# A change to a kernel

A Trainium2 kernel in raw Bass. Each change is traced through the code before it is run; then its result is given, and at the end why.

## The inputs

From the reference program:

~~~python
kernel_name = 'mk_xattn_ffn_d1_seqx_r4_8e6f6d'
~~~

The reference program's inputs, by name, type and shape:

~~~text
x: float32 [2, 1024, 256]
ctx_1024: float32 [2, 77, 256]
L0_xattn_W: float32 [256, 256]
L0_xattn_b: float32 [256]
L0_ffn_wf: float32 [256, 256]
L0_ffn_uf: float32 [256, 256]
L0_ffn_bf: float32 [256]
L0_ffn_wi: float32 [256, 256]
L0_ffn_ui: float32 [256, 256]
L0_ffn_bi: float32 [256]
L0_ffn_wc: float32 [256, 256]
L0_ffn_uc: float32 [256, 256]
L0_ffn_bc: float32 [256]
L0_ffn_wo: float32 [256, 256]
L0_ffn_uo: float32 [256, 256]
L0_ffn_bo: float32 [256]
L0_ffn_in_c: float32 [256]
~~~

## The kernel

This version passes the check below. Parts that the changes do not touch are left out, as marked.

~~~python
from contextlib import ExitStack
import concourse.bass as bass
from concourse import mybir
F32 = mybir.dt.float32
F32R = mybir.dt.float32r
ALU = mybir.AluOpType
ACT = mybir.ActivationFunctionType
AX = mybir.AxisListType
P = 128
STEPS, ROWS, D = 2, 1024, 256
KEYS = 77
KC = D // P
GROUPS = 2
SLAB = ROWS // GROUPS
TILES = SLAB // P
SLABS = GROUPS * STEPS
EPS = 1e-5
GATES = 3
HEAD = 3
RING = 4
V_GATE, V_ATTN, V_C0, V_COUNT = 0, GATES * KC, GATES * KC + KC, GATES * KC + 2 * KC
def build(nc, x, xT, ctx_w, wT, uT, vecs, bo, out):
    with ExitStack() as ctx:
        def sb(name, shape, dt=F32):
            return ctx.enter_context(nc.sbuf_tensor(name, shape, dt))
        def psum(name):
            return ctx.enter_context(nc.psum_tensor(name, [P, 512], F32))
        def sem(name):
            return ctx.enter_context(nc.semaphore(name))
        X = sb("X", [P, SLABS, TILES, D])
        XT = sb("XT", [P, 2, KC, SLAB])
        CW = sb("CW", [P, KC, D + STEPS * KEYS])
        W = sb("W", [P, KC, HEAD + 1, D])
        U = sb("U", [P, KC, HEAD + 1, D])
        W_hi = sb("W_hi", [P, KC, HEAD + 1, D], F32R)
        W_lo = sb("W_lo", [P, KC, HEAD + 1, D], F32R)
        U_hi = sb("U_hi", [P, KC, HEAD + 1, D], F32R)
        U_lo = sb("U_lo", [P, KC, HEAD + 1, D], F32R)
        vec = sb("vec", [P, V_COUNT])
        bo_all = sb("bo_all", [P, D])
        ident = sb("ident", [P, P])
        mean_w = sb("mean_w", [P, P])
        neg_half = sb("neg_half", [P, TILES])
        T_T = sb("T_T", [P, KC, STEPS * KEYS])
        Tc_T = sb("Tc_T", [P, KC, STEPS * KEYS])
        T_rows = sb("T_rows", [KEYS, STEPS, D])
        bias0 = sb("bias0", [P, GATES * KC])
        bias1 = sb("bias1", [P, GATES * KC])
        bias_u = sb("bias_u", [P, GATES * KC])
        st1 = sb("st1", [P, SLABS, TILES, 6])
        mv1 = sb("mv1", [P, SLABS, TILES, 2])
        ve1 = sb("ve1", [P, SLABS, TILES])
        rstd1 = sb("rstd1", [P, SLABS, TILES])
# ... lines 54 to 57 left out
        row_max = sb("row_max", [P, SLABS, TILES])
        exp_bias = sb("exp_bias", [P, SLABS, TILES])
        row_sum = sb("row_sum", [P, SLABS, TILES])
        row_rec = sb("row_rec", [P, SLABS, TILES])
        probs = sb("probs", [P, SLABS, TILES, KEYS])
        probs_n = sb("probs_n", [P, SLABS, TILES, KEYS])
        probs_T = sb("probs_T", [KEYS, 2, SLAB])
        H = sb("H", [P, 2, TILES, D])
        HT_hi = sb("HT_hi", [P, SLABS, KC, SLAB], F32R)
        HT_lo = sb("HT_lo", [P, SLABS, KC, SLAB], F32R)
        gate = sb("gate", [P, GATES, KC, SLAB])
        keep = sb("keep", [P, KC, SLAB])
        add = sb("add", [P, KC, SLAB])
        C = sb("C", [P, 2, KC, SLAB])
        C_hi = sb("C_hi", [P, 2, KC, SLAB], F32R)
        C_lo = sb("C_lo", [P, 2, KC, SLAB], F32R)
        head = sb("head", [P, TILES, STEPS, D])
        warm = sb("warm", [P, 1])
        idle = sb("idle", [P, P], mybir.dt.bfloat16)
        p_scores = psum("p_scores")
        p_probsT = psum("p_probsT")
        p_slab = [psum(f"p_slab{k}") for k in range(2)]
        p_ring = [psum(f"p_ring{k}") for k in range(RING)]
        p_head_c = [p_scores, p_probsT, *p_slab]
        def p_score(s):
            return p_ring[3] if s == 1 else p_scores
        def p_turn(s, a):
            return p_ring[2] if (s, a) == (0, 2) else p_probsT
        def p_att(s):
            return p_ring[2:4] if s == 1 else p_slab
        def parts(s):
            return ((0, 2), (2, TILES)) if s == 0 else ((0, TILES),)
        l_cw, l_vec, l_bo, l_w, l_u, l_wo, l_uo = (
            sem(n) for n in ("l_cw", "l_vec", "l_bo", "l_w", "l_u", "l_wo", "l_uo"))
        l_x = [sem(f"l_x{s}") for s in range(SLABS)]
        l_xT = [sem(f"l_xT{s}") for s in range(SLABS)]
        stored = [sem(f"stored{j}") for j in range(TILES)]
        s_warm = sem("s_warm")
        s_zero = sem("s_zero")
# ... lines 97 to 103 left out
        s_head_lo = sem("s_head_lo")
        s_uhi = sem("s_uhi")
        s_ulo = sem("s_ulo")
        s_tps = sem("s_tps")
        s_tT = sem("s_tT")
        s_tmean = sem("s_tmean")
        s_trows = sem("s_trows")
        s_tc = sem("s_tc")
        s_trc = sem("s_trc")
        s_bps = sem("s_bps")
        s_bu = sem("s_bu")
        s_bias = sem("s_bias")
        s_st1, s_mv1, s_ve1, s_rstd1 = (sem(n) for n in ("s_st1", "s_mv1", "s_ve1", "s_rstd1"))
        s_scores = sem("s_scores")
        s_max = sem("s_max")
        s_ebias = sem("s_ebias")
        s_exp = sem("s_exp")
# ... lines 121 to 123 left out
        s_pTc = sem("s_pTc")
        s_att = sem("s_att")
        s_x1 = sem("s_x1")
        s_st2, s_mv2, s_ve2, s_rstd2 = (sem(n) for n in ("s_st2", "s_mv2", "s_ve2", "s_rstd2"))
        s_h = sem("s_h")
        s_hT = sem("s_hT")
        s_hhi = sem("s_hhi")
        s_hlo = sem("s_hlo")
# ... lines 132 to 145 left out
        def taken(n):
            return n + 1 - TILES * sum(first["head", g] < n for g in range(GROUPS))
        def gate_of(i):
            return i // GATES, i % GATES
        block = ctx.enter_context(nc.Block())
        @block.sync
        def _(sp):
            sp.dma_start(CW[:], ctx_w).then_inc(l_cw, 16)
            sp.dma_start(vec[:], vecs).then_inc(l_vec, 16)
            def load_slab(s):
                if s >= 2:
                    sp.wait_ge(s_scores, s - 1)
                sp.dma_start(XT[:, s % 2], xT[:, s]).then_inc(l_xT[s], 16)
                g, t = s // STEPS, s % STEPS
                rows = x[t, g * SLAB:(g + 1) * SLAB, :].rearrange("(p j) d -> p j d", j=TILES)
                sp.dma_start(X[:, s], rows).then_inc(l_x[s], 16)
            load_slab(0)
            sp.dma_start(U[:, :, 0:GATES], uT[:, :, 0:GATES]).then_inc(l_u, 16)
            load_slab(1)
            sp.dma_start(W[:, :, 0:GATES], wT[:, :, 0:GATES]).then_inc(l_w, 16)
            load_slab(2)
            sp.dma_start(U[:, :, HEAD], uT[:, :, HEAD]).then_inc(l_uo, 16)
            sp.dma_start(W[:, :, HEAD], wT[:, :, HEAD]).then_inc(l_wo, 16)
            sp.dma_start(bo_all[:], bo.to_broadcast([P, D])).then_inc(l_bo, 16)
            load_slab(3)
            for g in range(GROUPS):
                for j in range(TILES):
                    sp.wait_ge(s_y[j % 2], g * TILES // 2 + j // 2 + 1)
                    rows = out[:, g * SLAB:(g + 1) * SLAB, :].rearrange("t (p j) d -> p j t d", j=TILES)
                    sp.dma_start(rows[:, j], X[:, STEPS * g:STEPS * (g + 1), j]).then_inc(stored[j], 16)
            for j in range(TILES):
                sp.wait_ge(stored[j], 16 * GROUPS)
        @block.gpsimd
        def _(pool):
            nc.gpsimd.memset(ident[:], 0.0).then_inc(s_zero, 1)
            pool.wait_ge(s_zero, 1)
            nc.gpsimd.affine_select(out=ident[:], in_=ident[:], compare_op=ALU.not_equal, fill=1.0, base=0,
                                    pattern=[[-1, P]], channel_multiplier=1).then_inc(s_ident, 1)
            nc.gpsimd.memset(neg_half[:], -0.5).then_inc(s_half, 1)
            pool.wait_ge(s_half, 1)
            def deviation1(s):
                pool.wait_ge(s_mv1, TILES * (s + 1))
                nc.gpsimd.tensor_scalar(ve1[:, s], mv1[:, s, :, 1], EPS, 1.0, ALU.add, ALU.mult).then_inc(s_ve1, 1)
                pool.wait_ge(s_ve1, s + 1)
                nc.gpsimd.tensor_tensor(rstd1[:, s], ve1[:, s], neg_half[:], ALU.pow).then_inc(s_rstd1, 1)
            def deviation2(s):
                for a, b in parts(s):
                    pool.wait_ge(s_mv2, TILES * s + b)
                    nc.gpsimd.tensor_scalar(ve2[:, s, a:b], mv2[:, s, a:b, 1], EPS, 1.0, ALU.add,
                                            ALU.mult).then_inc(s_ve2, b - a)
                    pool.wait_ge(s_ve2, TILES * s + b)
                    nc.gpsimd.tensor_tensor(rstd2[:, s, a:b], ve2[:, s, a:b], neg_half[:, a:b],
                                            ALU.pow).then_inc(s_rstd2, b - a)
            def lo(w_lo, w, w_hi, ready, count, done):
                pool.wait_ge(ready, count)
                nc.gpsimd.tensor_tensor(w_lo, w, w_hi.bitcast(F32), ALU.subtract).then_inc(done, 1)
            def w_lo(k):
                lo(W_lo[:, k, 0:GATES], W[:, k, 0:GATES], W_hi[:, k, 0:GATES], s_whi, k + 1, s_wlo)
            def u_lo(k):
                lo(U_lo[:, k, 0:GATES], U[:, k, 0:GATES], U_hi[:, k, 0:GATES], s_uhi, k + 1, s_ulo)
            def output(g, j):
                pool.wait_ge(s_tanh, TILES * g + j + 1)
                x1 = X[:, STEPS * g:STEPS * (g + 1), j]
                nc.gpsimd.tensor_tensor(x1, head[:, j], x1, ALU.add).then_inc(s_y[j % 2], 1)
            deviation1(0)
            deviation1(1)
            w_lo(0)
            deviation2(0)
            w_lo(1)
            deviation1(2)
            u_lo(0)
            deviation2(1)
            u_lo(1)
            deviation1(3)
            deviation2(2)
            lo(W_lo[:, :, HEAD], W[:, :, HEAD], W_hi[:, :, HEAD], s_head_hi, 1, s_head_lo)
            lo(U_lo[:, :, HEAD], U[:, :, HEAD], U_hi[:, :, HEAD], s_head_hi, 2, s_head_lo)
            deviation2(3)
            for g in range(GROUPS):
                for j in range(0, TILES, 2):
                    output(g, j)
        @block.scalar
        def _(act):
            act.wait_ge(s_warm, 1)
            nc.scalar.activation(warm[:], warm[:], ACT.Exp).then_inc(s_warm, 1)
            def exponentials(s):
                act.wait_ge(s_ebias, s + 1)
                for j in range(TILES):
                    e = nc.scalar.activation(probs[:, s, j], p_score(s)[:, j * KEYS:(j + 1) * KEYS], ACT.Exp,
                                             bias=exp_bias[:, s, j:j + 1], scale=rstd1[:, s, j:j + 1],
                                             accum_out=row_sum[:, s, j:j + 1])
                    e.then_inc(s_exp, 1)
            def probs_T_copy(s):
                if s >= 2:
                    act.wait_ge(s_att, 2 * (s - 1))
                for a, b in parts(s):
                    act.wait_ge(s_pT, TILES * s + b)
                    nc.scalar.copy(probs_T[:, s % 2, a * P:b * P], p_turn(s, a)[0:KEYS, a * P:b * P]).then_inc(s_pTc, b - a)
            def h_hi(s):
                for k in range(KC):
                    act.wait_ge(s_hT, KC * s + k + 1)
                    nc.scalar.copy(HT_hi[:, s, k], p_slab[k][:]).then_inc(s_hhi, 1)
            def gate_tanh(g, t, i):
                n = first["gates", g, t] + i
                oc, q = gate_of(i)
                act.wait_ge(s_ring, n + 1)
                if (t, i) == (0, 0):
                    act.wait_ge(s_bias, 4)
                if (g, t) != (0, 0):
                    act.wait_ge(s_keep, 4 * g + 2 * t + oc - 1)
                    act.wait_ge(s_add, 4 * g + 2 * t + oc - 1)
                bias = (bias0, bias1)[t]
                c = q * KC + oc
                nc.scalar.activation(gate[:, q, oc], p_ring[n % RING][:], ACT.Tanh, bias=bias[:, c:c + 1],
                                     scale=1.0 if q == 2 else 0.5).then_inc(s_act, 1)
# ... lines 261 to 270 left out
            def w_hi(k):
                act.wait_ge(l_w, 16)
                nc.scalar.copy(W_hi[:, k, 0:GATES], W[:, k, 0:GATES]).then_inc(s_whi, 1)
            def u_hi(k):
                act.wait_ge(l_u, 16)
                nc.scalar.copy(U_hi[:, k, 0:GATES], U[:, k, 0:GATES]).then_inc(s_uhi, 1)
            act.wait_ge(s_trows, 1)
            nc.scalar.copy(T_rows[:], p_slab[0][0:KEYS, :].rearrange("p (t d) -> p t d", t=STEPS)).then_inc(s_trc, 1)
            exponentials(0)
            u_hi(0)
            probs_T_copy(0)
            u_hi(1)
            w_hi(0)
            w_hi(1)
            exponentials(1)
            h_hi(0)
            probs_T_copy(1)
            gate_tanh(0, 0, 0)
            gate_tanh(0, 0, 1)
            exponentials(2)
            gate_tanh(0, 0, 2)
# ... lines 292 to 330 left out
        def _(dve):
            nc.vector.memset(idle[:].bitcast(F32), 0.0).then_inc(s_idle, 1)
            nc.vector.memset(warm[:], 0.0).then_inc(s_warm, 1)
            nc.vector.memset(mean_w[:], 1.0 / D).then_inc(s_mean, 1)
            def centre_t():
                dve.wait_ge(s_tmean, 1)
                for oc in range(KC):
                    nc.vector.tensor_tensor(Tc_T[:, oc], T_T[:, oc], p_probsT[:, 0:STEPS * KEYS],
                                            ALU.subtract).then_inc(s_tc, 1)
            def stats1(s):
                dve.wait_ge(l_x[s], 16)
                for j in range(TILES):
                    if (s, j) == (0, TILES - 1):
                        centre_t()
                    nc.vector.bn_stats(st1[:, s, j], X[:, s, j]).then_inc(s_st1, 1)
                for j in range(TILES):
                    dve.wait_ge(s_st1, TILES * s + j + 1)
                    nc.vector.bn_aggr(mv1[:, s, j], st1[:, s, j]).then_inc(s_mv1, 1)
            def score_max(s):
                dve.wait_ge(s_scores, s + 1)
                nc.vector.tensor_reduce(row_max[:, s], p_score(s)[:, 0:TILES * KEYS].rearrange("p (j k) -> p j k", j=TILES),
                                        AX.X, ALU.max).then_inc(s_max, 1)
                dve.wait_ge(s_max, s + 1)
                dve.wait_ge(s_rstd1, s + 1)
                nc.vector.scalar_tensor_tensor(exp_bias[:, s], row_max[:, s], -1.0, rstd1[:, s], ALU.mult,
                                               ALU.mult).then_inc(s_ebias, 1)
            def normalise(s):
                for a, b in parts(s):
                    dve.wait_ge(s_exp, TILES * s + b)
                    nc.vector.reciprocal(row_rec[:, s, a:b], row_sum[:, s, a:b]).then_inc(s_rec, b - a)
                    dve.wait_ge(s_rec, TILES * s + b)
                    rec = row_rec[:, s, a:b].unsqueeze(2).to_broadcast([P, b - a, KEYS])
                    nc.vector.tensor_tensor(probs_n[:, s, a:b], probs[:, s, a:b], rec, ALU.mult).then_inc(s_pn, b - a)
            def stats2(s, tiles):
                for j in tiles:
                    dve.wait_ge(s_st2, TILES * s + j + 1)
                    nc.vector.bn_aggr(mv2[:, s, j], st2[:, s, j]).then_inc(s_mv2, 1)
            def residual(s):
                for i in range(2):
# ... lines 370 to 375 left out
                    for j in tiles:
                        nc.vector.bn_stats(st2[:, s, j], X[:, s, j]).then_inc(s_st2, 1)
                    if (s, i) == (0, 0):
                        stats2(s, tiles)
                stats2(s, range(2 if s == 0 else 0, TILES))
            def layernorm(s):
                if s >= 2:
                    dve.wait_ge(s_hT, KC * (s - 1))
                for a, b in parts(s):
                    dve.wait_ge(s_rstd2, TILES * s + b)
                    for j in range(a, b):
                        nc.vector.tensor_scalar(H[:, s % 2, j], X[:, s, j], mv2[:, s, j, 0:1], rstd2[:, s, j:j + 1],
                                                ALU.subtract, ALU.mult).then_inc(s_h, 1)
            def h_lo(s):
                for k in range(KC):
                    dve.wait_ge(s_hhi, KC * s + k + 1)
                    nc.vector.tensor_tensor(HT_lo[:, s, k], p_slab[k][:], HT_hi[:, s, k].bitcast(F32),
                                            ALU.subtract).then_inc(s_hlo, 1)
            def state(g, t, oc):
                n = first["gates", g, t] + GATES * oc
                done = 4 * g + 2 * t + oc
                dve.wait_ge(s_act, taken(n))
                if done >= 2:
                    dve.wait_ge(s_c, done - 1)
                if t == 0:
                    nc.vector.tensor_scalar(keep[:, oc], gate[:, 0, oc], 1.0, vec[:, V_C0 + oc:V_C0 + oc + 1],
                                            ALU.add, ALU.mult).then_inc(s_keep, 1)
                else:
                    nc.vector.scalar_tensor_tensor(keep[:, oc], gate[:, 0, oc], 1.0, C[:, 0, oc],
                                                   ALU.add, ALU.mult).then_inc(s_keep, 1)
                dve.wait_ge(s_act, taken(n + GATES - 1))
                nc.vector.scalar_tensor_tensor(add[:, oc], gate[:, 1, oc], 1.0, gate[:, 2, oc],
                                               ALU.add, ALU.mult).then_inc(s_add, 1)
                dve.wait_ge(s_keep, done + 1)
                dve.wait_ge(s_add, done + 1)
                if g == 1:
                    dve.wait_ge(s_clo, 2 * t + oc + 1)
                nc.vector.scalar_tensor_tensor(C[:, t, oc], keep[:, oc], (1.0, 0.5)[t], add[:, oc],
                                               ALU.mult, ALU.add).then_inc(s_c, 1)
# ... lines 415 to 428 left out
            def head_sum(g, j):
                dve.wait_ge(s_hc, TILES * g + j + 1)
                dve.wait_ge(s_hb, TILES * g + j + 1)
                c = p_head_c[j][:, 0:D].unsqueeze(1).to_broadcast([P, STEPS, D])
                nc.vector.tensor_tensor(head[:, j], head[:, j], c, ALU.add).then_inc(s_pre, 1)
            def output(g, j):
                dve.wait_ge(s_tanh, TILES * g + j + 1)
                x1 = X[:, STEPS * g:STEPS * (g + 1), j]
                nc.vector.tensor_tensor(x1, head[:, j], x1, ALU.add).then_inc(s_y[j % 2], 1)
            dve.wait_ge(s_tps, 1)
            dve.wait_ge(l_vec, 16)
            for oc in range(KC):
                nc.vector.tensor_scalar(T_T[:, oc], p_scores[:, oc * 256:oc * 256 + STEPS * KEYS],
                                        vec[:, V_ATTN + oc:V_ATTN + oc + 1], None, ALU.add).then_inc(s_tT, 1)
            stats1(0)
            score_max(0)
            normalise(0)
# ... lines 446 to 499 left out
        @block.tensor
        def _(pe):
            mm = nc.tensor.matmul
            def scores(s):
                t = s % STEPS
                pe.wait_ge(l_xT[s], 16)
                pe.wait_ge(s_tc, KC)
                if s >= 2:
                    pe.wait_ge(s_exp, TILES * (2 * s - 3))
                for j in range(TILES):
                    for k in range(KC):
                        last = mm(p_score(s)[:, j * KEYS:(j + 1) * KEYS], XT[:, s % 2, k, j * P:(j + 1) * P],
                                  Tc_T[:, k, t * KEYS:(t + 1) * KEYS], start=(k == 0), stop=(k == KC - 1))
                last.then_inc(s_scores, 1)
            def probs_turn(s):
                for a, b in parts(s):
                    pe.wait_ge(s_pn, TILES * s + b)
                    if s >= 1:
                        pe.wait_ge(s_pTc, TILES * s)
                    for j in range(a, b):
                        last = nc.tensor.transpose(p_turn(s, a)[0:KEYS, j * P:(j + 1) * P], probs_n[:, s, j], ident[:])
                    last.then_inc(s_pT, b - a)
            def attend(s):
                if s == 0:
                    pe.wait_ge(s_trc, 1)
                if s == 1:
                    pe.wait_ge(s_exp, 2 * TILES)
                if s >= 2:
                    pe.wait_ge(s_hlo, KC * s)
                for j in range(TILES):
                    if j % 2 == 0:
                        pe.wait_ge(s_pTc, TILES * s + (2 if (s, j) == (0, 0) else TILES))
                    a = mm(p_att(s)[j // 2][:, (j % 2) * D:(j % 2 + 1) * D], probs_T[:, s % 2, j * P:(j + 1) * P],
                           T_rows[:, s % STEPS], start=True, stop=True)
                    if j % 2:
                        a.then_inc(s_att, 1)
            def h_turn(s):
                pe.wait_ge(s_h, TILES * (s + 1))
                if s == 1:
                    pe.wait_ge(s_hlo, KC)
                for k in range(KC):
                    for j in range(TILES):
                        last = nc.tensor.transpose(p_slab[k][:, j * P:(j + 1) * P], H[:, s % 2, j, k * P:(k + 1) * P],
                                                   ident[:])
                    last.then_inc(s_hT, 1)
            def split3(k):
                return ((0, 0), (0, 1), (1, 0))
            def wait_bank(n):
                for g in range(GROUPS):
                    if 0 <= n - RING - first["head", g] < TILES:
                        pe.wait_ge(s_hb, TILES * g + n - RING - first["head", g] + 1)
                        return
                if n >= RING:
                    pe.wait_ge(s_act, taken(n - RING))
            def gate_w(g, t, i):
                oc, q = gate_of(i)
                n = first["gates", g, t] + i
                s = STEPS * g + t
                if n == 0:
                    pe.wait_ge(s_wlo, KC)
                if n == 1:
                    pe.wait_ge(s_bu, 1)
                if n in (2, 3):
                    pe.wait_ge(s_x1, 4)
                wait_bank(n)
                for k in range(KC):
                    pe.wait_ge(s_hlo, KC * s + k + 1)
                    for a, b in split3(k):
                        last = mm(p_ring[n % RING][:], (W_hi, W_lo)[a][:, k, q, oc * P:(oc + 1) * P],
                                  (HT_hi, HT_lo)[b][:, s, k], start=(k == 0 and a == b),
                                  stop=(t == 0 and k == KC - 1 and a == 1))
                if t == 0:
                    last.then_inc(s_ring, 1)
            def gate_u(g, i):
                oc, q = gate_of(i)
                n = first["gates", g, 1] + i
                if g == 0 and i == 0:
                    pe.wait_ge(s_ulo, KC)
                for k in range(KC):
                    if i == 0:
                        pe.wait_ge(s_clo, 4 * g + k + 1)
                    for a, b in split3(k):
                        last = mm(p_ring[n % RING][:], (U_hi, U_lo)[a][:, k, q, oc * P:(oc + 1) * P],
                                  (C_hi, C_lo)[b][:, 0, k], start=False, stop=(k == KC - 1 and a == 1))
                last.then_inc(s_ring, 1)
            def head_w(g, j):
# ... lines 586 to 589 left out
                for t in range(STEPS):
                    for k in range(KC):
                        for a, b in split3(k):
                            last = mm(p_ring[n % RING][:, t * D:(t + 1) * D],
                                      (HT_hi, HT_lo)[a][:, STEPS * g + t, k, j * P:(j + 1) * P],
                                      (W_hi, W_lo)[b][:, k, HEAD], start=(k == 0 and a == b),
                                      stop=(k == KC - 1 and a == 1))
                last.then_inc(s_ring, 1)
            def head_c_part(g, j):
                if g == 0:
                    pe.wait_ge(*((s_exp, TILES * SLABS), (s_pTc, TILES * SLABS), (s_hlo, KC * SLABS), (s_hlo, KC * SLABS))[j])
                else:
                    pe.wait_ge(s_pre, j + 1)
                for k in range(KC):
                    if j == 0:
                        pe.wait_ge(s_clo, 4 * g + 2 + k + 1)
                    for a, b in split3(k):
                        last = mm(p_head_c[j][:, 0:D], (C_hi, C_lo)[a][:, 1, k, j * P:(j + 1) * P],
                                  (U_hi, U_lo)[b][:, k, HEAD], start=(k == 0 and a == b),
                                  stop=(k == KC - 1 and a == 1))
                last.then_inc(s_hc, 1)
            def keep_warm(n):
                for _ in range(n):
                    mm(p_ring[0][:, 0:P], idle[:], idle[:], start=True, stop=True)
            def u_c0(oc):
                pe.wait_ge(l_u, 16)
                pe.wait_ge(l_vec, 16)
                for q in range(GATES):
                    c = q * KC + oc
                    for k in range(KC):
                        last = mm(p_ring[1][:, c:c + 1], U[:, k, q, oc * P:(oc + 1) * P],
                                  vec[:, V_C0 + k:V_C0 + k + 1], start=(k == 0), stop=(k == KC - 1))
                        keep_warm(2)
                last.then_inc(s_bps, 1)
            pe.wait_ge(s_idle, 1)
            keep_warm(32)
            pe.wait_ge(l_cw, 16)
            for oc in range(KC):
                for k in range(KC):
                    last = mm(p_scores[:, oc * 256:oc * 256 + STEPS * KEYS], CW[:, k, oc * P:(oc + 1) * P],
                              CW[:, k, D:D + STEPS * KEYS], start=(k == 0), stop=(k == KC - 1))
            last.then_inc(s_tps, 1)
            pe.wait_ge(s_tT, KC)
            pe.wait_ge(s_mean, 1)
            for oc in range(KC):
                last = mm(p_probsT[:, 0:STEPS * KEYS], mean_w[:], T_T[:, oc], start=(oc == 0), stop=(oc == KC - 1))
            last.then_inc(s_tmean, 1)
            pe.wait_ge(s_ident, 1)
            for t in range(STEPS):
                for oc in range(KC):
                    last = nc.tensor.transpose(p_slab[0][0:KEYS, t * D + oc * P:t * D + (oc + 1) * P],
                                               T_T[:, oc, t * KEYS:(t + 1) * KEYS], ident[:])
            last.then_inc(s_trows, 1)
            keep_warm(10)
            scores(0)
            u_c0(0)
            keep_warm(20)
            probs_turn(0)
            keep_warm(8)
            attend(0)
            scores(1)
            scores(2)
            u_c0(1)
            keep_warm(4)
            h_turn(0)
# ... lines 655 to 665 left out
            attend(2)
            for i in range(4):
                gate_w(0, 1, i)
            scores(3)
            gate_u(0, 0)
            gate_u(0, 1)
            gate_w(0, 1, 4)
# ... lines 673 to 701 left out
def kernel(**inputs):
    import numpy as np
    import concourse.bacc as bacc
    from concourse.bass_utils import run_bass_kernel_spmd
    def rows(name):
        return np.asarray(inputs[name])
    def chunks(a):
        return a.reshape(KC, P, -1).transpose(1, 0, 2)
    x = rows("x")
    xT = x.reshape(STEPS, GROUPS, P, TILES, KC, P).transpose(5, 1, 0, 4, 3, 2).reshape(P, SLABS, KC, SLAB)
    ctx_w = np.concatenate([chunks(rows("L0_xattn_W").T), chunks(rows("ctx_1024").reshape(-1, D).T)], axis=2)
    wT = np.stack([chunks(rows("L0_ffn_" + n).T) for n in ("wf", "wi", "wc", "wo")], axis=2)
    uT = np.stack([chunks(rows("L0_ffn_" + n).T) for n in ("uf", "ui", "uc", "uo")], axis=2)
    vecs = np.concatenate([rows(n).reshape(KC, P).T for n in
                           ("L0_ffn_bf", "L0_ffn_bi", "L0_ffn_bc", "L0_xattn_b", "L0_ffn_in_c")], axis=1)
    arrays = {"x": x, "xT": xT, "ctx_w": ctx_w, "wT": wT, "uT": uT, "vecs": vecs,
              "bo": rows("L0_ffn_bo").reshape(1, D)}
    arrays = {n: np.ascontiguousarray(a) for n, a in arrays.items()}
    nc = bacc.Bacc("TRN2", target_bir_lowering=False, num_devices=1)
    aps = {n: nc.dram_tensor(n, a.shape, F32, kind="ExternalInput").ap() for n, a in arrays.items()}
    out = nc.dram_tensor("out", x.shape, F32, kind="ExternalOutput").ap()
    build(nc, out=out, **aps)
# ... lines 724 to 726 left out
~~~

## The check

Each version is built for the chip and then run in the instruction-level simulator with its race detector on. The run must end, and the outputs must be finite and agree with the reference within bounds. A version can fail by a data race, a semaphore race, a deadlock, NaN or inf, wrong values, a read of memory that it has not written, or a refusal by the build. The simulator fills memory that was never written with NaN and refuses most reads of bytes that still belong to an earlier tile.

## Change 1, to the kernel above

~~~diff
--- before.py
+++ after.py
@@ -17,9 +17,11 @@
 EPS = 1e-5
 GATES = 3
 HEAD = 3
+IDLE = 32
 RING = 4
+CW_COLS = D + STEPS * KEYS
 V_GATE, V_ATTN, V_C0, V_COUNT = 0, GATES * KC, GATES * KC + KC, GATES * KC + 2 * KC
-def build(nc, x, xT, ctx_w, wT, uT, vecs, bo, out):
+def build(nc, x, xT, vec_cw, wT, uT, bo, out):
     with ExitStack() as ctx:
         def sb(name, shape, dt=F32):
             return ctx.enter_context(nc.sbuf_tensor(name, shape, dt))
@@ -29,20 +31,25 @@
             return ctx.enter_context(nc.semaphore(name))
         X = sb("X", [P, SLABS, TILES, D])
         XT = sb("XT", [P, 2, KC, SLAB])
-        CW = sb("CW", [P, KC, D + STEPS * KEYS])
+        vec_CW = sb("vec_CW", [P, V_COUNT + KC * CW_COLS])
+        vec = vec_CW[:, 0:V_COUNT]
+        CW = vec_CW[:, V_COUNT:].rearrange("p (k c) -> p k c", k=KC)
         W = sb("W", [P, KC, HEAD + 1, D])
         U = sb("U", [P, KC, HEAD + 1, D])
         W_hi = sb("W_hi", [P, KC, HEAD + 1, D], F32R)
         W_lo = sb("W_lo", [P, KC, HEAD + 1, D], F32R)
         U_hi = sb("U_hi", [P, KC, HEAD + 1, D], F32R)
         U_lo = sb("U_lo", [P, KC, HEAD + 1, D], F32R)
-        vec = sb("vec", [P, V_COUNT])
         bo_all = sb("bo_all", [P, D])
         ident = sb("ident", [P, P])
         mean_w = sb("mean_w", [P, P])
         neg_half = sb("neg_half", [P, TILES])
         T_T = sb("T_T", [P, KC, STEPS * KEYS])
         Tc_T = sb("Tc_T", [P, KC, STEPS * KEYS])
+        w_stats = sb("w_stats", [P, KC, 6])
+        w_mean = sb("w_mean", [P, KC, 2])
+        W_c = sb("W_c", [P, KC, D])
+        b_c = sb("b_c", [P, KC])
         T_rows = sb("T_rows", [KEYS, STEPS, D])
         bias0 = sb("bias0", [P, GATES * KC])
         bias1 = sb("bias1", [P, GATES * KC])
@@ -73,12 +80,15 @@
         C_lo = sb("C_lo", [P, 2, KC, SLAB], F32R)
         head = sb("head", [P, TILES, STEPS, D])
         warm = sb("warm", [P, 1])
-        idle = sb("idle", [P, P], mybir.dt.bfloat16)
+        idle = sb("idle", [P, IDLE], mybir.dt.bfloat16)
         p_scores = psum("p_scores")
         p_probsT = psum("p_probsT")
         p_slab = [psum(f"p_slab{k}") for k in range(2)]
         p_ring = [psum(f"p_ring{k}") for k in range(RING)]
         p_head_c = [p_scores, p_probsT, *p_slab]
+        p_t = (p_slab[1], p_ring[2])
+        p_tc = (p_probsT, p_slab[0])
+        p_bmean = p_ring[3]
         def p_score(s):
             return p_ring[3] if s == 1 else p_scores
         def p_turn(s, a):
@@ -87,10 +97,12 @@
             return p_ring[2:4] if s == 1 else p_slab
         def parts(s):
             return ((0, 2), (2, TILES)) if s == 0 else ((0, TILES),)
-        l_cw, l_vec, l_bo, l_w, l_u, l_wo, l_uo = (
-            sem(n) for n in ("l_cw", "l_vec", "l_bo", "l_w", "l_u", "l_wo", "l_uo"))
-        l_x = [sem(f"l_x{s}") for s in range(SLABS)]
-        l_xT = [sem(f"l_xT{s}") for s in range(SLABS)]
+        def quarters(s, a, k):
+            return KC * (a // 2) + k + 1 if s == 0 else 2 * KC * s + 2 * (k + 1)
+        l_bo, l_w, l_u, l_wo, l_uo = (sem(n) for n in ("l_bo", "l_w", "l_u", "l_wo", "l_uo"))
+        l_cw = [sem(f"l_cw{k}") for k in range(KC)]
+        l_x = {(s, a): sem(f"l_x{s}_{a}") for s in range(SLABS) for a, _ in parts(s)}
+        l_xT = {(s, a): sem(f"l_xT{s}_{a}") for s in range(SLABS) for a, _ in parts(s)}
         stored = [sem(f"stored{j}") for j in range(TILES)]
         s_warm = sem("s_warm")
         s_zero = sem("s_zero")
@@ -104,9 +116,14 @@
         s_head_lo = sem("s_head_lo")
         s_uhi = sem("s_uhi")
         s_ulo = sem("s_ulo")
+        s_wst = sem("s_wst")
+        s_wmean = sem("s_wmean")
+        s_bmean = sem("s_bmean")
+        s_bc = sem("s_bc")
         s_tps = sem("s_tps")
         s_tT = sem("s_tT")
-        s_tmean = sem("s_tmean")
+        s_wc = sem("s_wc")
+        s_tcps = sem("s_tcps")
         s_trows = sem("s_trows")
         s_tc = sem("s_tc")
         s_trc = sem("s_trc")
@@ -150,19 +167,21 @@
         block = ctx.enter_context(nc.Block())
         @block.sync
         def _(sp):
-            sp.dma_start(CW[:], ctx_w).then_inc(l_cw, 16)
-            sp.dma_start(vec[:], vecs).then_inc(l_vec, 16)
+            n = V_COUNT + CW_COLS
+            sp.dma_start(vec_CW[:, 0:n], vec_cw[:, 0:n]).then_inc(l_cw[0], 16)
+            sp.dma_start(vec_CW[:, n:], vec_cw[:, n:]).then_inc(l_cw[1], 16)
             def load_slab(s):
                 if s >= 2:
-                    sp.wait_ge(s_scores, s - 1)
-                sp.dma_start(XT[:, s % 2], xT[:, s]).then_inc(l_xT[s], 16)
-                g, t = s // STEPS, s % STEPS
-                rows = x[t, g * SLAB:(g + 1) * SLAB, :].rearrange("(p j) d -> p j d", j=TILES)
-                sp.dma_start(X[:, s], rows).then_inc(l_x[s], 16)
+                    sp.wait_ge(s_scores, TILES * (s - 1))
+                for a, b in parts(s):
+                    g, t = s // STEPS, s % STEPS
+                    rows = x[t, g * SLAB:(g + 1) * SLAB, :].rearrange("(p j) d -> p j d", j=TILES)
+                    sp.dma_start(X[:, s, a:b], rows[:, a:b]).then_inc(l_x[s, a], 16)
+                    sp.dma_start(XT[:, s % 2, :, a * P:b * P], xT[:, s, :, a * P:b * P]).then_inc(l_xT[s, a], 16)
             load_slab(0)
+            sp.dma_start(W[:, :, 0:GATES], wT[:, :, 0:GATES]).then_inc(l_w, 16)
+            load_slab(1)
             sp.dma_start(U[:, :, 0:GATES], uT[:, :, 0:GATES]).then_inc(l_u, 16)
-            load_slab(1)
-            sp.dma_start(W[:, :, 0:GATES], wT[:, :, 0:GATES]).then_inc(l_w, 16)
             load_slab(2)
             sp.dma_start(U[:, :, HEAD], uT[:, :, HEAD]).then_inc(l_uo, 16)
             sp.dma_start(W[:, :, HEAD], wT[:, :, HEAD]).then_inc(l_wo, 16)
@@ -184,10 +203,13 @@
             nc.gpsimd.memset(neg_half[:], -0.5).then_inc(s_half, 1)
             pool.wait_ge(s_half, 1)
             def deviation1(s):
-                pool.wait_ge(s_mv1, TILES * (s + 1))
-                nc.gpsimd.tensor_scalar(ve1[:, s], mv1[:, s, :, 1], EPS, 1.0, ALU.add, ALU.mult).then_inc(s_ve1, 1)
-                pool.wait_ge(s_ve1, s + 1)
-                nc.gpsimd.tensor_tensor(rstd1[:, s], ve1[:, s], neg_half[:], ALU.pow).then_inc(s_rstd1, 1)
+                for a, b in parts(s):
+                    pool.wait_ge(s_mv1, TILES * s + b)
+                    nc.gpsimd.tensor_scalar(ve1[:, s, a:b], mv1[:, s, a:b, 1], EPS, 1.0, ALU.add,
+                                            ALU.mult).then_inc(s_ve1, b - a)
+                    pool.wait_ge(s_ve1, TILES * s + b)
+                    nc.gpsimd.tensor_tensor(rstd1[:, s, a:b], ve1[:, s, a:b], neg_half[:, a:b],
+                                            ALU.pow).then_inc(s_rstd1, b - a)
             def deviation2(s):
                 for a, b in parts(s):
                     pool.wait_ge(s_mv2, TILES * s + b)
@@ -229,12 +251,13 @@
             act.wait_ge(s_warm, 1)
             nc.scalar.activation(warm[:], warm[:], ACT.Exp).then_inc(s_warm, 1)
             def exponentials(s):
-                act.wait_ge(s_ebias, s + 1)
-                for j in range(TILES):
-                    e = nc.scalar.activation(probs[:, s, j], p_score(s)[:, j * KEYS:(j + 1) * KEYS], ACT.Exp,
-                                             bias=exp_bias[:, s, j:j + 1], scale=rstd1[:, s, j:j + 1],
-                                             accum_out=row_sum[:, s, j:j + 1])
-                    e.then_inc(s_exp, 1)
+                for a, b in parts(s):
+                    act.wait_ge(s_ebias, TILES * s + b)
+                    for j in range(a, b):
+                        e = nc.scalar.activation(probs[:, s, j], p_score(s)[:, j * KEYS:(j + 1) * KEYS], ACT.Exp,
+                                                 bias=exp_bias[:, s, j:j + 1], scale=rstd1[:, s, j:j + 1],
+                                                 accum_out=row_sum[:, s, j:j + 1])
+                        e.then_inc(s_exp, 1)
             def probs_T_copy(s):
                 if s >= 2:
                     act.wait_ge(s_att, 2 * (s - 1))
@@ -242,9 +265,10 @@
                     act.wait_ge(s_pT, TILES * s + b)
                     nc.scalar.copy(probs_T[:, s % 2, a * P:b * P], p_turn(s, a)[0:KEYS, a * P:b * P]).then_inc(s_pTc, b - a)
             def h_hi(s):
-                for k in range(KC):
-                    act.wait_ge(s_hT, KC * s + k + 1)
-                    nc.scalar.copy(HT_hi[:, s, k], p_slab[k][:]).then_inc(s_hhi, 1)
+                for a, b in parts(s):
+                    for k in range(KC):
+                        act.wait_ge(s_hT, quarters(s, a, k))
+                        nc.scalar.copy(HT_hi[:, s, k, a * P:b * P], p_slab[k][:, a * P:b * P]).then_inc(s_hhi, (b - a) // 2)
             def gate_tanh(g, t, i):
                 n = first["gates", g, t] + i
                 oc, q = gate_of(i)
@@ -274,17 +298,20 @@
             def u_hi(k):
                 act.wait_ge(l_u, 16)
                 nc.scalar.copy(U_hi[:, k, 0:GATES], U[:, k, 0:GATES]).then_inc(s_uhi, 1)
+            act.wait_ge(s_tps, KC)
+            for oc in range(KC):
+                nc.scalar.add(T_T[:, oc], p_t[oc][:, 0:STEPS * KEYS], vec[:, V_ATTN + oc:V_ATTN + oc + 1]).then_inc(s_tT, 1)
             act.wait_ge(s_trows, 1)
             nc.scalar.copy(T_rows[:], p_slab[0][0:KEYS, :].rearrange("p (t d) -> p t d", t=STEPS)).then_inc(s_trc, 1)
             exponentials(0)
-            u_hi(0)
             probs_T_copy(0)
-            u_hi(1)
             w_hi(0)
             w_hi(1)
             exponentials(1)
             h_hi(0)
             probs_T_copy(1)
+            u_hi(0)
+            u_hi(1)
             gate_tanh(0, 0, 0)
             gate_tanh(0, 0, 1)
             exponentials(2)
@@ -332,28 +359,24 @@
             nc.vector.memset(idle[:].bitcast(F32), 0.0).then_inc(s_idle, 1)
             nc.vector.memset(warm[:], 0.0).then_inc(s_warm, 1)
             nc.vector.memset(mean_w[:], 1.0 / D).then_inc(s_mean, 1)
-            def centre_t():
-                dve.wait_ge(s_tmean, 1)
-                for oc in range(KC):
-                    nc.vector.tensor_tensor(Tc_T[:, oc], T_T[:, oc], p_probsT[:, 0:STEPS * KEYS],
-                                            ALU.subtract).then_inc(s_tc, 1)
             def stats1(s):
-                dve.wait_ge(l_x[s], 16)
-                for j in range(TILES):
-                    if (s, j) == (0, TILES - 1):
-                        centre_t()
-                    nc.vector.bn_stats(st1[:, s, j], X[:, s, j]).then_inc(s_st1, 1)
-                for j in range(TILES):
-                    dve.wait_ge(s_st1, TILES * s + j + 1)
-                    nc.vector.bn_aggr(mv1[:, s, j], st1[:, s, j]).then_inc(s_mv1, 1)
+                for a, b in parts(s):
+                    dve.wait_ge(l_x[s, a], 16)
+                    for j in range(a, b):
+                        nc.vector.bn_stats(st1[:, s, j], X[:, s, j]).then_inc(s_st1, 1)
+                    for j in range(a, b):
+                        dve.wait_ge(s_st1, TILES * s + j + 1)
+                        nc.vector.bn_aggr(mv1[:, s, j], st1[:, s, j]).then_inc(s_mv1, 1)
             def score_max(s):
-                dve.wait_ge(s_scores, s + 1)
-                nc.vector.tensor_reduce(row_max[:, s], p_score(s)[:, 0:TILES * KEYS].rearrange("p (j k) -> p j k", j=TILES),
-                                        AX.X, ALU.max).then_inc(s_max, 1)
-                dve.wait_ge(s_max, s + 1)
-                dve.wait_ge(s_rstd1, s + 1)
-                nc.vector.scalar_tensor_tensor(exp_bias[:, s], row_max[:, s], -1.0, rstd1[:, s], ALU.mult,
-                                               ALU.mult).then_inc(s_ebias, 1)
+                for a, b in parts(s):
+                    dve.wait_ge(s_scores, TILES * s + b)
+                    nc.vector.tensor_reduce(row_max[:, s, a:b],
+                                            p_score(s)[:, a * KEYS:b * KEYS].rearrange("p (j k) -> p j k", j=b - a),
+                                            AX.X, ALU.max).then_inc(s_max, b - a)
+                    dve.wait_ge(s_max, TILES * s + b)
+                    dve.wait_ge(s_rstd1, TILES * s + b)
+                    nc.vector.scalar_tensor_tensor(exp_bias[:, s, a:b], row_max[:, s, a:b], -1.0, rstd1[:, s, a:b],
+                                                   ALU.mult, ALU.mult).then_inc(s_ebias, b - a)
             def normalise(s):
                 for a, b in parts(s):
                     dve.wait_ge(s_exp, TILES * s + b)
@@ -380,17 +403,19 @@
                 stats2(s, range(2 if s == 0 else 0, TILES))
             def layernorm(s):
                 if s >= 2:
-                    dve.wait_ge(s_hT, KC * (s - 1))
+                    dve.wait_ge(s_hT, 2 * KC * (s - 1))
                 for a, b in parts(s):
                     dve.wait_ge(s_rstd2, TILES * s + b)
                     for j in range(a, b):
                         nc.vector.tensor_scalar(H[:, s % 2, j], X[:, s, j], mv2[:, s, j, 0:1], rstd2[:, s, j:j + 1],
                                                 ALU.subtract, ALU.mult).then_inc(s_h, 1)
             def h_lo(s):
-                for k in range(KC):
-                    dve.wait_ge(s_hhi, KC * s + k + 1)
-                    nc.vector.tensor_tensor(HT_lo[:, s, k], p_slab[k][:], HT_hi[:, s, k].bitcast(F32),
-                                            ALU.subtract).then_inc(s_hlo, 1)
+                for a, b in parts(s):
+                    for k in range(KC):
+                        dve.wait_ge(s_hhi, quarters(s, a, k))
+                        c = slice(a * P, b * P)
+                        nc.vector.tensor_tensor(HT_lo[:, s, k, c], p_slab[k][:, c], HT_hi[:, s, k, c].bitcast(F32),
+                                                ALU.subtract).then_inc(s_hlo, (b - a) // 2)
             def state(g, t, oc):
                 n = first["gates", g, t] + GATES * oc
                 done = 4 * g + 2 * t + oc
@@ -435,11 +460,23 @@
                 dve.wait_ge(s_tanh, TILES * g + j + 1)
                 x1 = X[:, STEPS * g:STEPS * (g + 1), j]
                 nc.vector.tensor_tensor(x1, head[:, j], x1, ALU.add).then_inc(s_y[j % 2], 1)
-            dve.wait_ge(s_tps, 1)
-            dve.wait_ge(l_vec, 16)
+            for k in range(KC):
+                dve.wait_ge(l_cw[k], 16)
+                nc.vector.bn_stats(w_stats[:, k], CW[:, k, 0:D]).then_inc(s_wst, 1)
+                dve.wait_ge(s_wst, k + 1)
+                nc.vector.bn_aggr(w_mean[:, k], w_stats[:, k]).then_inc(s_wmean, 1)
+                dve.wait_ge(s_wmean, k + 1)
+                nc.vector.tensor_scalar(W_c[:, k], CW[:, k, 0:D], w_mean[:, k, 0:1], None,
+                                        ALU.subtract).then_inc(s_wc, 1)
+                if k == 0:
+                    dve.wait_ge(s_bmean, 1)
+                    nc.vector.tensor_tensor(b_c[:], vec[:, V_ATTN:V_ATTN + KC], p_bmean[:, 0:1].to_broadcast([P, KC]),
+                                            ALU.subtract).then_inc(s_bc, 1)
             for oc in range(KC):
-                nc.vector.tensor_scalar(T_T[:, oc], p_scores[:, oc * 256:oc * 256 + STEPS * KEYS],
-                                        vec[:, V_ATTN + oc:V_ATTN + oc + 1], None, ALU.add).then_inc(s_tT, 1)
+                dve.wait_ge(s_tcps, oc + 1)
+                dve.wait_ge(s_bc, 1)
+                nc.vector.tensor_scalar(Tc_T[:, oc], p_tc[oc][:, 0:STEPS * KEYS], b_c[:, oc:oc + 1], None,
+                                        ALU.add).then_inc(s_tc, 1)
             stats1(0)
             score_max(0)
             normalise(0)
@@ -500,22 +537,26 @@
         @block.tensor
         def _(pe):
             mm = nc.tensor.matmul
-            def scores(s):
+            def scores(s, a, b):
                 t = s % STEPS
-                pe.wait_ge(l_xT[s], 16)
+                pe.wait_ge(l_xT[s, a], 16)
                 pe.wait_ge(s_tc, KC)
+                if s == 1:
+                    pe.wait_ge(s_bc, 1)
                 if s >= 2:
                     pe.wait_ge(s_exp, TILES * (2 * s - 3))
-                for j in range(TILES):
+                for j in range(a, b):
                     for k in range(KC):
                         last = mm(p_score(s)[:, j * KEYS:(j + 1) * KEYS], XT[:, s % 2, k, j * P:(j + 1) * P],
                                   Tc_T[:, k, t * KEYS:(t + 1) * KEYS], start=(k == 0), stop=(k == KC - 1))
-                last.then_inc(s_scores, 1)
+                last.then_inc(s_scores, b - a)
             def probs_turn(s):
                 for a, b in parts(s):
                     pe.wait_ge(s_pn, TILES * s + b)
                     if s >= 1:
                         pe.wait_ge(s_pTc, TILES * s)
+                    if (s, a) == (0, 2):
+                        pe.wait_ge(s_tT, KC)
                     for j in range(a, b):
                         last = nc.tensor.transpose(p_turn(s, a)[0:KEYS, j * P:(j + 1) * P], probs_n[:, s, j], ident[:])
                     last.then_inc(s_pT, b - a)
@@ -525,7 +566,7 @@
                 if s == 1:
                     pe.wait_ge(s_exp, 2 * TILES)
                 if s >= 2:
-                    pe.wait_ge(s_hlo, KC * s)
+                    pe.wait_ge(s_hlo, 2 * KC * s)
                 for j in range(TILES):
                     if j % 2 == 0:
                         pe.wait_ge(s_pTc, TILES * s + (2 if (s, j) == (0, 0) else TILES))
@@ -534,14 +575,17 @@
                     if j % 2:
                         a.then_inc(s_att, 1)
             def h_turn(s):
-                pe.wait_ge(s_h, TILES * (s + 1))
+                if s == 0:
+                    pe.wait_ge(s_x1, 2)
                 if s == 1:
-                    pe.wait_ge(s_hlo, KC)
-                for k in range(KC):
-                    for j in range(TILES):
-                        last = nc.tensor.transpose(p_slab[k][:, j * P:(j + 1) * P], H[:, s % 2, j, k * P:(k + 1) * P],
-                                                   ident[:])
-                    last.then_inc(s_hT, 1)
+                    pe.wait_ge(s_hlo, 2 * KC)
+                for a, b in parts(s):
+                    pe.wait_ge(s_h, TILES * s + b)
+                    for k in range(KC):
+                        for j in range(a, b):
+                            last = nc.tensor.transpose(p_slab[k][:, j * P:(j + 1) * P],
+                                                       H[:, s % 2, j, k * P:(k + 1) * P], ident[:])
+                        last.then_inc(s_hT, (b - a) // 2)
             def split3(k):
                 return ((0, 0), (0, 1), (1, 0))
             def wait_bank(n):
@@ -563,7 +607,7 @@
                     pe.wait_ge(s_x1, 4)
                 wait_bank(n)
                 for k in range(KC):
-                    pe.wait_ge(s_hlo, KC * s + k + 1)
+                    pe.wait_ge(s_hlo, quarters(s, parts(s)[-1][0], k))
                     for a, b in split3(k):
                         last = mm(p_ring[n % RING][:], (W_hi, W_lo)[a][:, k, q, oc * P:(oc + 1) * P],
                                   (HT_hi, HT_lo)[b][:, s, k], start=(k == 0 and a == b),
@@ -597,7 +641,8 @@
                 last.then_inc(s_ring, 1)
             def head_c_part(g, j):
                 if g == 0:
-                    pe.wait_ge(*((s_exp, TILES * SLABS), (s_pTc, TILES * SLABS), (s_hlo, KC * SLABS), (s_hlo, KC * SLABS))[j])
+                    pe.wait_ge(*((s_exp, TILES * SLABS), (s_pTc, TILES * SLABS), (s_hlo, 2 * KC * SLABS),
+                                 (s_hlo, 2 * KC * SLABS))[j])
                 else:
                     pe.wait_ge(s_pre, j + 1)
                 for k in range(KC):
@@ -610,10 +655,9 @@
                 last.then_inc(s_hc, 1)
             def keep_warm(n):
                 for _ in range(n):
-                    mm(p_ring[0][:, 0:P], idle[:], idle[:], start=True, stop=True)
+                    mm(p_ring[0][0:IDLE, 0:P], idle[:], idle[:, 0:1].to_broadcast([P, P]), start=True, stop=True)
             def u_c0(oc):
                 pe.wait_ge(l_u, 16)
-                pe.wait_ge(l_vec, 16)
                 for q in range(GATES):
                     c = q * KC + oc
                     for k in range(KC):
@@ -622,33 +666,41 @@
                         keep_warm(2)
                 last.then_inc(s_bps, 1)
             pe.wait_ge(s_idle, 1)
-            keep_warm(32)
-            pe.wait_ge(l_cw, 16)
-            for oc in range(KC):
-                for k in range(KC):
-                    last = mm(p_scores[:, oc * 256:oc * 256 + STEPS * KEYS], CW[:, k, oc * P:(oc + 1) * P],
-                              CW[:, k, D:D + STEPS * KEYS], start=(k == 0), stop=(k == KC - 1))
-            last.then_inc(s_tps, 1)
-            pe.wait_ge(s_tT, KC)
+            keep_warm(40)
+            pe.wait_ge(l_cw[0], 16)
             pe.wait_ge(s_mean, 1)
             for oc in range(KC):
-                last = mm(p_probsT[:, 0:STEPS * KEYS], mean_w[:], T_T[:, oc], start=(oc == 0), stop=(oc == KC - 1))
-            last.then_inc(s_tmean, 1)
+                last = mm(p_bmean[:, 0:1], mean_w[:], vec[:, V_ATTN + oc:V_ATTN + oc + 1], start=(oc == 0),
+                          stop=(oc == KC - 1))
+            last.then_inc(s_bmean, 1)
+            for w, ready, banks, done in ((CW, l_cw, p_t, s_tps), (W_c, None, p_tc, s_tcps)):
+                for k in range(KC):
+                    if ready:
+                        pe.wait_ge(ready[k], 16)
+                    else:
+                        pe.wait_ge(s_wc, k + 1)
+                    for oc in range(KC):
+                        last = mm(banks[oc][:, 0:STEPS * KEYS], w[:, k, oc * P:(oc + 1) * P], CW[:, k, D:],
+                                  start=(k == 0), stop=(k == KC - 1))
+                        if k == KC - 1:
+                            last.then_inc(done, 1)
+            keep_warm(8)
+            scores(0, 0, 2)
             pe.wait_ge(s_ident, 1)
+            pe.wait_ge(s_tT, KC)
             for t in range(STEPS):
                 for oc in range(KC):
                     last = nc.tensor.transpose(p_slab[0][0:KEYS, t * D + oc * P:t * D + (oc + 1) * P],
                                                T_T[:, oc, t * KEYS:(t + 1) * KEYS], ident[:])
             last.then_inc(s_trows, 1)
-            keep_warm(10)
-            scores(0)
-            u_c0(0)
+            scores(0, 2, TILES)
             keep_warm(20)
             probs_turn(0)
             keep_warm(8)
             attend(0)
-            scores(1)
-            scores(2)
+            scores(1, 0, TILES)
+            u_c0(0)
+            scores(2, 0, TILES)
             u_c0(1)
             keep_warm(4)
             h_turn(0)
@@ -666,7 +718,7 @@
             attend(2)
             for i in range(4):
                 gate_w(0, 1, i)
-            scores(3)
+            scores(3, 0, TILES)
             gate_u(0, 0)
             gate_u(0, 1)
             gate_w(0, 1, 4)
@@ -709,12 +761,13 @@
         return a.reshape(KC, P, -1).transpose(1, 0, 2)
     x = rows("x")
     xT = x.reshape(STEPS, GROUPS, P, TILES, KC, P).transpose(5, 1, 0, 4, 3, 2).reshape(P, SLABS, KC, SLAB)
-    ctx_w = np.concatenate([chunks(rows("L0_xattn_W").T), chunks(rows("ctx_1024").reshape(-1, D).T)], axis=2)
     wT = np.stack([chunks(rows("L0_ffn_" + n).T) for n in ("wf", "wi", "wc", "wo")], axis=2)
     uT = np.stack([chunks(rows("L0_ffn_" + n).T) for n in ("uf", "ui", "uc", "uo")], axis=2)
     vecs = np.concatenate([rows(n).reshape(KC, P).T for n in
                            ("L0_ffn_bf", "L0_ffn_bi", "L0_ffn_bc", "L0_xattn_b", "L0_ffn_in_c")], axis=1)
-    arrays = {"x": x, "xT": xT, "ctx_w": ctx_w, "wT": wT, "uT": uT, "vecs": vecs,
+    w_ctx = np.concatenate([chunks(rows("L0_xattn_W").T), chunks(rows("ctx_1024").reshape(-1, D).T)], axis=2)
+    vec_cw = np.concatenate([vecs, w_ctx.reshape(P, -1)], axis=1)
+    arrays = {"x": x, "xT": xT, "vec_cw": vec_cw, "wT": wT, "uT": uT,
               "bo": rows("L0_ffn_bo").reshape(1, D)}
     arrays = {n: np.ascontiguousarray(a) for n, a in arrays.items()}
     nc = bacc.Bacc("TRN2", target_bir_lowering=False, num_devices=1)
~~~

### Trace

1. Hunks in order.
- Constants: IDLE=32, CW_COLS=410. `build` takes `vec_cw`.
- `vec_CW` [128,830] replaces `CW` and `vec`, which become views. New `w_stats`, `w_mean`, `W_c`, `b_c`. `idle` narrows to 32 columns.
- Bank aliases: `p_t` = slab1, ring2; `p_tc` = probsT, slab0; `p_bmean` = ring3.
- Semaphores: `l_cw[k]`; `l_x`, `l_xT` keyed by (slab, part); `s_wst`, `s_wmean`, `s_bmean`, `s_bc`, `s_wc`, `s_tcps` added; `l_vec`, `s_tmean` removed.
- SP: two packed loads, per-part X and XT loads, W before U.
- Pool: `deviation1` by parts.
- ACT: `exponentials`, `h_hi` by parts; `T_T` formed here; `u_hi` moved later.
- DVE: `centre_t` removed; `stats1`, `score_max`, `h_lo` by parts; W and bias centred first.
- PE: `scores(s,a,b)`, `h_turn` by parts, smaller `keep_warm`, new prologue, `u_c0(0)` later.
- Host: the arrays are packed.

2. Packing. V_COUNT = 6+2+2 = 10, and the width is 10+2*410 = 830. The first DMA covers columns 0:420, which are the vectors and chunk k=0; the second covers 420:830, chunk k=1. `w_ctx.reshape(P, -1)` lays k outside c, matching `rearrange("p (k c) -> p k c", k=KC)`. `vec` is guarded by `l_cw[0]`: DVE and PE wait on it directly, and ACT reaches it through `s_tps`, whose matmuls follow PE's waits. The printed `l_vec` users are all removed or changed.

3. Centring algebra. The removed path subtracted the mean over 256 output features of `T_T`. Each row of `CW[:, k, 0:D]` holds all 256 outputs for one input feature, so `w_mean[:, k, 0:1]` is the mean to remove, and the bias mean is `mean_w` (1/256) applied to both bias chunks. `W_c` times context plus `b_c` gives the same centred table. The bn_stats, bn_aggr and subtract chain waits `s_wst` and `s_wmean` at k+1, as the Trainium skill asks on VectorE, where the drain does not make a read-after-write safe. `b_c` has one PSUM input and one SBUF input, which is legal, and `s_bc` guards its later use.

4. Prologue banks. For `CW`, oc 0 goes to slab1 and oc 1 to ring2, so the k-outer loop opens two groups in separate banks and no start clears the other's written-bits. `s_tps` reaches 2, and ACT waits 2. `W_c` uses probsT and slab0; `s_tcps` reaches 1 then 2, and DVE waits oc+1. Is slab0 overwritten early by the `T_rows` transposes? They follow `scores(0, 0, 2)`, which waits `s_tc` at 2, so both reads are done. Ring2 is reused by `probs_turn(0)` after `s_tT`; slab1 by `attend(0)` after `s_trc`; ring3 by `scores(1)` after `s_bc`.

5. Could the prologue lock up? PE needs `l_cw[0]` and `s_mean`, then issues bmean. DVE finishes W_c[0], waits `s_bmean`, then W_c[1]. PE's W_c pass waits `s_wc` 1 then 2. Neither needs anything later from the other. `keep_warm` has M=32 into ring0 partitions 0:32, with a zero-step moving operand of 128 columns; `idle` as F32 is 16 words, all zeroed. No cycle appears.

6. Loads. `load_slab(2)` waits `s_scores` 4: scores(0) contributes 2+2, so XT slot 0 is free. `load_slab(3)` waits 8, reached after scores(1). `scores(2)` waits `s_exp` 4 and `scores(3)` waits 12, so p_scores is drained before each. `u_c0(0)` still needs only `l_u`, with the U load issued before load_slab(2). The DVE bias code that consumes `s_bps` is left out.

7. Counts in `quarters`. Slab 0: part 0 gives 1,2 and part 2 gives 3,4, matching increments of 1 in part-then-k order. Slab 1: 6 and 8, with increments of 2. Slab 3 ends at 16 = 2*KC*SLABS, as `head_c_part` expects. `gate_w` in slab 0 waits 3 and 4, the later halves. `layernorm(2)` waits `s_hT` 4 and `h_turn(1)` waits `s_hlo` 4; both agree.

8. Does splitting `scores(0)` keep PE and its readers apart in p_scores? Tile j occupies columns 77j to 77j+77, so all four tiles are in one 2 KiB bank, on all 128 partitions. `scores(0, 0, 2)` writes columns 0:154 and raises `s_scores` to 2. `score_max(0)` then passes `dve.wait_ge(s_scores, TILES * s + b)` with b=2 and reads 0:154. ACT reads the same columns after `s_ebias` 2.

9. PE's later `scores(0, 2, TILES)` writes 154:308 of that bank. Its gates are `l_xT[0, 2]`, `s_tc`, and program order behind `s_ident`, `s_tT` and the transposes. None follows from DVE's row_max of part 0 or from ACT's exponentials of tiles 0 and 1. In the other direction, DVE's part-0 read waits only 2, not 4. The bytes are disjoint, but the Trainium skill's PSUM page makes the hazard bank by quadrant: a TensorE write with a VectorE or ScalarE access collides even at disjoint columns.

10. Could timing separate them? DVE runs all of `stats1(0)`, including `l_x[0, 2]`, before its part-0 maximum. XT's part-2 DMA is issued right after that X load, and PE then issues four fp32 matmuls. The two events lie close together and no semaphore fixes which is first, so the access pair is unordered.

11. `h_turn(0)` repeats the pattern. Part 0 fills columns 0:256 of slab0 and slab1 and signals `s_hT` 1 and 2; ACT's `h_hi(0)` and DVE's `h_lo(0)` read them. PE's part 2 waits only `s_h` 4, from layernorm, before writing columns 256:512 of the same banks. Also ACT's read of slab k part 2 is not ordered with DVE's `h_lo` read of slab k part 0. By contrast, `probs_turn(0)` uses probsT and ring2 for its two parts, and `attend(0)` has one bank per pair of tiles.

12. Bodies partly left out: c_hi, c_lo, head_bias, head_tanh, head_w, kernel, residual. None adds a wait that orders the unordered pairs of steps 8 to 11.

13. Weighing. The centring, counts, loads and aliases close. The earliest fault is p_scores: PE writing tiles 2 and 3 with nothing ordering it against reads of tiles 0 and 1 in that bank. The slab banks follow. The forecast is a PSUM bank conflict reported as a data race; the doubt is whether the detector treats disjoint columns of a bank as conflicting.

Verdict before the run: it fails with a data race (chance of passing: 35 in 100).

### Result

The version failed with a data race.

~~~text
PsumBankConflict: PSUM bank conflict (core 0): DVE READ(p_scores) and the earlier PE WRITE(p_scores) both use PSUM bank 0, partitions 0-31, and nothing orders them: the earlier instruction is PE instruction #70 and engine DVE is only synchronized with PE instructions through #62.
Prior Instruction I-820 :  PE Matmult out=[dt.float32@p_scores_set+231:[[512, 128], [1, 77]]] in=[dt.float32@Tc_T_set+154:[[308, 128], [1, 77]], dt.float32@XT_set+896:[[2048, 128], [1, 128]]] start_tensor_calc=False stop_tensor_calc=True tile_size=(128, 128) tile_position=(0, 0)  update:S[s_scores]+=2
Current Instruction I-396 : DVE TensorReduce out=[dt.float32@row_max_set:[[16, 128], [1, 2]]] in=[dt.float32@p_scores_set:[[512, 128], [77, 2], [1, 77]]] op=AluOpType.max axis=AxisListType.X  update:S[s_max]+=2
~~~

## Trying a fix

Steps 8 and 9 found it: PE #70 (I-820, tile 3, +231) is unordered against DVE's I-396, synchronized only through #62. Each part of slab 0 needs its own bank: `p_ring[1]`, idle until `u_c0(0)`. Step 11's slabs need likewise, with waits covering both chunks.

~~~diff
--- before.py
+++ after.py
@@ -90,6 +90,10 @@
         p_tc = (p_probsT, p_slab[0])
         p_bmean = p_ring[3]
-        def p_score(s):
+        def p_score(s, a):
+            if (s, a) == (0, 2):
+                return p_ring[1]
             return p_ring[3] if s == 1 else p_scores
+        def p_h(s, a, k):
+            return p_slab[a // 2][:, k * 2 * P:(k + 1) * 2 * P] if s == 0 else p_slab[k][:]
         def p_turn(s, a):
             return p_ring[2] if (s, a) == (0, 2) else p_probsT
@@ -99,5 +103,5 @@
             return ((0, 2), (2, TILES)) if s == 0 else ((0, TILES),)
         def quarters(s, a, k):
-            return KC * (a // 2) + k + 1 if s == 0 else 2 * KC * s + 2 * (k + 1)
+            return KC * (a // 2 + 1) if s == 0 else 2 * KC * s + 2 * (k + 1)
         l_bo, l_w, l_u, l_wo, l_uo = (sem(n) for n in ("l_bo", "l_w", "l_u", "l_wo", "l_uo"))
         l_cw = [sem(f"l_cw{k}") for k in range(KC)]
@@ -255,5 +259,5 @@
                     act.wait_ge(s_ebias, TILES * s + b)
                     for j in range(a, b):
-                        e = nc.scalar.activation(probs[:, s, j], p_score(s)[:, j * KEYS:(j + 1) * KEYS], ACT.Exp,
+                        e = nc.scalar.activation(probs[:, s, j], p_score(s, a)[:, j * KEYS:(j + 1) * KEYS], ACT.Exp,
                                                  bias=exp_bias[:, s, j:j + 1], scale=rstd1[:, s, j:j + 1],
                                                  accum_out=row_sum[:, s, j:j + 1])
@@ -269,5 +273,5 @@
                     for k in range(KC):
                         act.wait_ge(s_hT, quarters(s, a, k))
-                        nc.scalar.copy(HT_hi[:, s, k, a * P:b * P], p_slab[k][:, a * P:b * P]).then_inc(s_hhi, (b - a) // 2)
+                        nc.scalar.copy(HT_hi[:, s, k, a * P:b * P], p_h(s, a, k)).then_inc(s_hhi, (b - a) // 2)
             def gate_tanh(g, t, i):
                 n = first["gates", g, t] + i
@@ -372,5 +376,5 @@
                     dve.wait_ge(s_scores, TILES * s + b)
                     nc.vector.tensor_reduce(row_max[:, s, a:b],
-                                            p_score(s)[:, a * KEYS:b * KEYS].rearrange("p (j k) -> p j k", j=b - a),
+                                            p_score(s, a)[:, a * KEYS:b * KEYS].rearrange("p (j k) -> p j k", j=b - a),
                                             AX.X, ALU.max).then_inc(s_max, b - a)
                     dve.wait_ge(s_max, TILES * s + b)
@@ -415,5 +419,5 @@
                         dve.wait_ge(s_hhi, quarters(s, a, k))
                         c = slice(a * P, b * P)
-                        nc.vector.tensor_tensor(HT_lo[:, s, k, c], p_slab[k][:, c], HT_hi[:, s, k, c].bitcast(F32),
+                        nc.vector.tensor_tensor(HT_lo[:, s, k, c], p_h(s, a, k), HT_hi[:, s, k, c].bitcast(F32),
                                                 ALU.subtract).then_inc(s_hlo, (b - a) // 2)
             def state(g, t, oc):
@@ -548,5 +552,5 @@
                 for j in range(a, b):
                     for k in range(KC):
-                        last = mm(p_score(s)[:, j * KEYS:(j + 1) * KEYS], XT[:, s % 2, k, j * P:(j + 1) * P],
+                        last = mm(p_score(s, a)[:, j * KEYS:(j + 1) * KEYS], XT[:, s % 2, k, j * P:(j + 1) * P],
                                   Tc_T[:, k, t * KEYS:(t + 1) * KEYS], start=(k == 0), stop=(k == KC - 1))
                 last.then_inc(s_scores, b - a)
@@ -584,5 +588,5 @@
                     for k in range(KC):
                         for j in range(a, b):
-                            last = nc.tensor.transpose(p_slab[k][:, j * P:(j + 1) * P],
+                            last = nc.tensor.transpose(p_h(s, a, k)[:, (j - a) * P:(j - a + 1) * P],
                                                        H[:, s % 2, j, k * P:(k + 1) * P], ident[:])
                         last.then_inc(s_hT, (b - a) // 2)
~~~

The score parts now use separate banks, and `attend(0)` waits out the `p_ring[1]` readers before `u_c0(0)`. Slab 0's transposed parts likewise use `p_slab[0]` and `p_slab[1]`; waits of 2 and 4 order PE, ACT and DVE inside each. Increments are unchanged and slab 0 still brings `s_hT`, `s_hhi` and `s_hlo` to 4, so no count becomes unreachable. Left-out bodies could still hold an early use of `p_ring[1]` or another count that change 1 missed. Success looks likely, with that doubt remaining. Chance of passing: 80 in 100.

The patched version passed the check.

The run confirms that the patch cures the fault, though it was not run on a chip. The slab-bank hunks were not tested alone, so they are not proven needed. The new `quarters` gives up the per-chunk start in slab 0: `h_hi(0)` and `h_lo(0)` now wait for both chunks of a part, which the shared bank needs. `gate_w` at k = 0 now waits for `s_hlo` 4 instead of 3, more order than it needs.

## Why change 1 failed

The deciding rule, in the message and on the Trainium skill's PSUM page, is bank by quadrant: disjoint columns do not help. Before the change, all four score tiles of slab 0 preceded the one `s_scores` increment that `score_max` waited for, so PE had finished in the bank.

A chip would be exposed whenever the accesses overlap: the page measured `PSUM_COLLISION`, status 1004 and mostly wrong data for colliding readers. This kernel on a chip: not run.

The trace in hindsight. The forecast was right, by the right cause; steps 8 and 9 decided it, and both hold. The result settles the doubt in step 13, since the detector does count disjoint columns of a bank as a conflict. Step 12 rested on left-out lines where it says that none adds a wait; the `p_scores` pair does not need that, because its lines are all printed. Step 6 is wrong that `u_c0(0)` "still needs only `l_u`": it waited for `l_vec` too before the change, and it still reads `vec`, which PE's earlier wait on `l_cw[0]` now covers. The hazard of `h_turn(0)` in step 11 was not reached by the message; the patched version removes it by giving each part of slab 0 its own slab bank. The trace did not name DVE's part-2 maximum against ACT's part-0 exponentials in the same bank, two reads that `p_score(s, a)` also separates.

To carry over. When a change splits a PSUM producer so that a reader may start on the first half, check that the second half lies in another bank or in other 32-partition quadrants, or that a wait orders PE's second half against the first half's readers; unordered accesses to disjoint columns of one bank in the same quadrant can still collide.
